# First version of the whole macaron block: two MoE half-FFN passes woven step by step around a Mamba-style mixer, with hand-placed semaphores on five engines

A Trainium2 kernel in raw Bass, reviewed for correctness before it was run.

## The reference

~~~python
import numpy as np
import jax
import jax.numpy as jnp
def _softmax(x, axis=-1):
    return jax.nn.softmax(x, axis=axis)
def _gelu(x):
    return jax.nn.gelu(x, approximate=True)
def _silu(x):
    return jax.nn.silu(x)
def _sigmoid(x):
    return jax.nn.sigmoid(x)
def _layernorm(x, axis=-1, eps=1e-05):
    m = jnp.mean(x, axis=axis, keepdims=True)
    v = jnp.var(x, axis=axis, keepdims=True)
    return (x - m) / jnp.sqrt(v + eps)
def _scatter_add(tgt, idx, src, axis=0):
    return tgt.at[idx].add(src)
def _segment_sum(src, seg, n):
    return jax.ops.segment_sum(src, seg, n)
kernel_name = 'mk_macaron_d1_jaxref_r8_c2c39a'
def setup_inputs(seed: int=0):
    np.random.seed(seed)
    _w = jnp.asarray
    def _L0_attn_setup():
        import jax, jax.numpy as jnp
        import numpy as np
        from jax import lax
        D_MODEL, D_STATE, D_CONV, EXPAND = (128, 16, 4, 2)
        D_INNER = EXPAND * D_MODEL
        DT_RANK = (D_MODEL + 15) // 16
        B, T = (4, 256)
        def _causal_depthwise_conv(xb, conv_w, conv_b):
            inp = xb.transpose(0, 2, 1)
            ker = conv_w[:, None, :]
            dn = lax.conv_dimension_numbers(inp.shape, ker.shape, ('NCH', 'OIH', 'NCH'))
            out = lax.conv_general_dilated(inp, ker, window_strides=(1,), padding=[(D_CONV - 1, 0)], dimension_numbers=dn, feature_group_count=D_INNER)
            return (out + conv_b[None, :, None]).transpose(0, 2, 1)
        key = jax.random.key(seed)
        ks = jax.random.split(key, 10)
        s = lambda fan_in: 1.0 / np.sqrt(fan_in)
        return {'x': jax.random.normal(ks[0], (B, T, D_MODEL), dtype=jnp.float32), 'in_proj_w': jax.random.normal(ks[1], (D_MODEL, 2 * D_INNER), dtype=jnp.float32) * s(D_MODEL), 'conv_w': jax.random.normal(ks[2], (D_INNER, D_CONV), dtype=jnp.float32) * s(D_CONV), 'conv_b': jax.random.normal(ks[3], (D_INNER,), dtype=jnp.float32) * 0.1, 'x_proj_w': jax.random.normal(ks[4], (D_INNER, DT_RANK + 2 * D_STATE), dtype=jnp.float32) * s(D_INNER), 'dt_proj_w': jax.random.normal(ks[5], (DT_RANK, D_INNER), dtype=jnp.float32) * s(DT_RANK), 'dt_proj_b': jax.random.normal(ks[6], (D_INNER,), dtype=jnp.float32) * 0.1, 'A_log': jax.random.normal(ks[7], (D_INNER, D_STATE), dtype=jnp.float32) * 0.5, 'D_param': jnp.ones((D_INNER,), dtype=jnp.float32), 'out_proj_w': jax.random.normal(ks[8], (D_INNER, D_MODEL), dtype=jnp.float32) * s(D_INNER)}
    _L0_attn_in = _L0_attn_setup()
    def _L0_ffn_setup():
        import jax, jax.numpy as jnp
        import numpy as np
        B, S, D, E, K = (2, 256, 128, 8, 2)
        H = 4 * D
        key = jax.random.key(seed)
        ks = jax.random.split(key, 6)
        x = jax.random.normal(ks[0], (B, S, D), dtype=jnp.float32)
        lim_g = np.sqrt(6.0 / (D + E)).astype(np.float32)
        W_gate = jax.random.uniform(ks[1], (D, E), minval=-lim_g, maxval=lim_g, dtype=jnp.float32)
        lim1 = np.sqrt(1.0 / D).astype(np.float32)
        lim2 = np.sqrt(1.0 / H).astype(np.float32)
        W1 = jax.random.uniform(ks[2], (E, D, H), minval=-lim1, maxval=lim1, dtype=jnp.float32)
        b1 = jax.random.uniform(ks[3], (E, H), minval=-lim1, maxval=lim1, dtype=jnp.float32)
        W2 = jax.random.uniform(ks[4], (E, H, D), minval=-lim2, maxval=lim2, dtype=jnp.float32)
        b2 = jax.random.uniform(ks[5], (E, D), minval=-lim2, maxval=lim2, dtype=jnp.float32)
        return {'x': x, 'W_gate': W_gate, 'W1': W1, 'b1': b1, 'W2': W2, 'b2': b2}
    _L0_ffn_in = _L0_ffn_setup()
    _d = {'L0_attn_x': _L0_attn_in['x'], 'L0_attn_in_proj_w': _L0_attn_in['in_proj_w'], 'L0_attn_conv_w': _L0_attn_in['conv_w'], 'L0_attn_conv_b': _L0_attn_in['conv_b'], 'L0_attn_x_proj_w': _L0_attn_in['x_proj_w'], 'L0_attn_dt_proj_w': _L0_attn_in['dt_proj_w'], 'L0_attn_dt_proj_b': _L0_attn_in['dt_proj_b'], 'L0_attn_A_log': _L0_attn_in['A_log'], 'L0_attn_D_param': _L0_attn_in['D_param'], 'L0_attn_out_proj_w': _L0_attn_in['out_proj_w'], 'L0_ffn_W_gate': _L0_ffn_in['W_gate'], 'L0_ffn_W1': _L0_ffn_in['W1'], 'L0_ffn_b1': _L0_ffn_in['b1'], 'L0_ffn_W2': _L0_ffn_in['W2'], 'L0_ffn_b2': _L0_ffn_in['b2']}
    _x0 = _d['L0_attn_x']
    _d['L0_attn_x'] = jax.random.normal(jax.random.fold_in(jax.random.key(seed), 1), (4, 512, 128), dtype=_x0.dtype)
    del _x0
    return _d
def reference(L0_attn_x, L0_attn_in_proj_w, L0_attn_conv_w, L0_attn_conv_b, L0_attn_x_proj_w, L0_attn_dt_proj_w, L0_attn_dt_proj_b, L0_attn_A_log, L0_attn_D_param, L0_attn_out_proj_w, L0_ffn_W_gate, L0_ffn_W1, L0_ffn_b1, L0_ffn_W2, L0_ffn_b2):
    def _L0_attn_ref(x, in_proj_w, conv_w, conv_b, x_proj_w, dt_proj_w, dt_proj_b, A_log, D_param, out_proj_w):
        import jax, jax.numpy as jnp
        import numpy as np
        from jax import lax
        D_MODEL, D_STATE, D_CONV, EXPAND = (128, 16, 4, 2)
        D_INNER = EXPAND * D_MODEL
        DT_RANK = (D_MODEL + 15) // 16
        B, T = (4, 256)
        def _causal_depthwise_conv(xb, conv_w, conv_b):
            inp = xb.transpose(0, 2, 1)
            ker = conv_w[:, None, :]
            dn = lax.conv_dimension_numbers(inp.shape, ker.shape, ('NCH', 'OIH', 'NCH'))
            out = lax.conv_general_dilated(inp, ker, window_strides=(1,), padding=[(D_CONV - 1, 0)], dimension_numbers=dn, feature_group_count=D_INNER)
            return (out + conv_b[None, :, None]).transpose(0, 2, 1)
        xz = x @ in_proj_w
        xb, z = jnp.split(xz, 2, axis=-1)
        xb = jax.nn.silu(_causal_depthwise_conv(xb, conv_w, conv_b))
        proj = xb @ x_proj_w
        dt = jax.nn.softplus(proj[..., :DT_RANK] @ dt_proj_w + dt_proj_b)
        b = proj[..., DT_RANK:DT_RANK + D_STATE]
        c = proj[..., DT_RANK + D_STATE:]
        a = -jnp.exp(A_log)
        def step(state, ts):
            u_t, dt_t, b_t, c_t = ts
            da = jnp.exp(dt_t[:, :, None] * a)
            dbu = dt_t[:, :, None] * b_t[:, None, :] * u_t[:, :, None]
            state = da * state + dbu
            y_t = jnp.einsum('bds,bs->bd', state, c_t)
            return (state, y_t)
        state0 = jnp.zeros((x.shape[0], D_INNER, D_STATE), dtype=x.dtype)
        to_t = lambda v: jnp.swapaxes(v, 0, 1)
        _, ys = lax.scan(step, state0, (to_t(xb), to_t(dt), to_t(b), to_t(c)))
        y = jnp.swapaxes(ys, 0, 1)
        y = (y + D_param * xb) * jax.nn.silu(z)
        return y @ out_proj_w
    def _L0_ffn_ref(x, W_gate, W1, b1, W2, b2):
        import jax, jax.numpy as jnp
        import numpy as np
        B, S, D, E, K = (2, 256, 128, 8, 2)
        H = 4 * D
        gate = jnp.einsum('bsd,de->bse', x, W_gate)
        kth = jax.lax.top_k(gate, K)[0][..., -1:]
        mask = jax.nn.softmax(jnp.where(gate >= kth, gate, -jnp.inf), axis=-1)
        h = jax.nn.relu(jnp.einsum('bsd,edh->bseh', x, W1) + b1)
        y = jnp.einsum('bseh,ehd->bsed', h, W2) + b2
        return (y * mask[..., None]).mean(axis=-2)
    x = L0_attn_x
    x = x + 0.5 * _L0_ffn_ref(_layernorm(x, axis=-1), L0_ffn_W_gate, L0_ffn_W1, L0_ffn_b1, L0_ffn_W2, L0_ffn_b2)
    x = x + _L0_attn_ref(_layernorm(x, axis=-1), L0_attn_in_proj_w, L0_attn_conv_w, L0_attn_conv_b, L0_attn_x_proj_w, L0_attn_dt_proj_w, L0_attn_dt_proj_b, L0_attn_A_log, L0_attn_D_param, L0_attn_out_proj_w)
    x = x + 0.5 * _L0_ffn_ref(_layernorm(x, axis=-1), L0_ffn_W_gate, L0_ffn_W1, L0_ffn_b1, L0_ffn_W2, L0_ffn_b2)
    return x
_drawn_inputs = setup_inputs
def setup_inputs(seed=0):
    import zlib
    import numpy as np
    out = dict(_drawn_inputs(seed))
    spreads = {'L0_attn_D_param': (1.0, 0.2)}
    factors = {'L0_ffn_W_gate': 3.018, 'L0_ffn_W1': 3.243, 'L0_ffn_b1': 26.881, 'L0_ffn_b2': 8.0}
    for name, (base, spread) in spreads.items():
        noise = np.random.default_rng([zlib.crc32(name.encode()), seed]).standard_normal(out[name].shape)
        drawn = base * np.exp(spread * noise) if base else spread * noise
        out[name] = jnp.asarray(drawn.astype(out[name].dtype))
    for name, factor in factors.items():
        out[name] = (out[name] * factor).astype(out[name].dtype)
    return out
~~~

## The kernel

A first version; none has passed the check yet.

The kernel keeps the residual on chip and runs FFN, selective-scan mixer and FFN for four sequences. It weaves the mixer of one sequence with FFN passes of others so that all engines stay busy. FFN up-projection and mixer in-projection use float32r hi/lo splits in three matmuls, while gating and the remaining dense projections stay in fp32. B and C rows are spread over partitions by a one-hot float32r matmul. All ordering is by counted semaphores, and every engine walks the same global list of steps.

~~~python
from contextlib import ExitStack
import concourse.bass as bass
from concourse import mybir
def macaron_kernel(nc, x, in_proj_w, conv_w, conv_b, x_proj_w, dt_proj_w, dt_proj_b, A_log, D_param,
                   out_proj_w, W_gate, W1, b1, W2, b2, ident_in, out):
    f32, f32r = mybir.dt.float32, mybir.dt.float32r
    ALU, ACT, AX = mybir.AluOpType, mybir.ActivationFunctionType, mybir.AxisListType
    P = 128
    B, T, D = x.shape
    TT = T // P
    E, _, H = W1.shape
    HT = H // P
    UNITS = E * HT
    DI = conv_w.shape[0]
    NH = DI // P
    TAPS = conv_w.shape[1]
    S = A_log.shape[1]
    R = dt_proj_w.shape[0]
    EPS = 1e-5
    FFN_SCALE = 0.5 / E
    ctx = ExitStack()
    with ctx:
        def sb(name, shape, dt=f32):
            return ctx.enter_context(nc.sbuf_tensor(name, shape, dt))
        def sem(name):
            return ctx.enter_context(nc.semaphore(name))
        ident = sb("ident", [P, P])
        w1_stage = sb("w1_stage", [P, 2, H])
        w1_hi = sb("w1_hi", [P, E, H], f32r)
        w1_lo = sb("w1_lo", [P, E, H], f32r)
        w2 = sb("w2", [P, E, HT, D])
        VECS = UNITS + 3 * NH
        vec_rows = sb("vec_rows", [VECS, P])
        vec_cols = sb("vec_cols", [P, VECS])
        b2_sb = sb("b2_sb", [E, D])
        w_gate = sb("w_gate", [P, E])
        in_stage = sb("in_stage", [P, 2 * DI])
        in_hi = sb("in_hi", [P, 2 * DI], f32r)
        in_lo = sb("in_lo", [P, 2 * DI], f32r)
        conv_sb = sb("conv_sb", [P, NH, TAPS])
        conv_half = sb("conv_half", [P, NH, TAPS])
        convb_half = sb("convb_half", [P, NH])
        xproj_sb = sb("xproj_sb", [P, NH, 2 * S + R])
        dtw_sb = sb("dtw_sb", [2 * S + R, DI])
        alog_sb = sb("alog_sb", [P, NH, S])
        aexp_sb = sb("aexp_sb", [P, NH, S])
        a_neg = sb("a_neg", [P, NH, S])
        convb_sb, dtb_sb, dskip_sb = (vec_cols[:, UNITS + i * NH:UNITS + (i + 1) * NH] for i in range(3))
        outp_sb = sb("outp_sb", [P, NH, D])
        outp_half = sb("outp_half", [P, NH, D])
        spread = sb("spread", [4 * S, 2 * S, P], f32r)
        neg_half = sb("neg_half", [P, TT])
        xres = sb("xres", [P, B, TT, D])
        f_stat = sb("f_stat", [P, TT, 6])
        f_mv = sb("f_mv", [P, TT, 2])
        f_var = sb("f_var", [P, TT])
        f_rstd = sb("f_rstd", [P, TT])
        f_norm = sb("f_norm", [P, TT, D])
        f_xT = sb("f_xT", [P, T])
        f_xhi = sb("f_xhi", [P, T], f32r)
        f_xlo = sb("f_xlo", [P, T], f32r)
        gate = sb("gate", [P, TT, E])
        top = sb("top", [P, TT, 8])
        gshift = sb("gshift", [P, TT, E])
        gkeep = sb("gkeep", [P, TT, E])
        gexp = sb("gexp", [P, TT, E])
        gsum = sb("gsum", [P, TT])
        grec = sb("grec", [P, TT])
        mask = sb("mask", [P, TT, E])
        maskT = sb("maskT", [E, T])
        mask_bc = sb("mask_bc", [P, E, T])
        NHB = 4
        hid = sb("hid", [P, NHB, T])
        y_part = sb("y_part", [P, 2, T])
        y_sum = sb("y_sum", [P, T])
        m_stat = sb("m_stat", [P, TT, 6])
        m_mv = sb("m_mv", [P, TT, 2])
        m_var = sb("m_var", [P, TT])
        m_rstd = sb("m_rstd", [P, TT])
        m_norm = sb("m_norm", [P, TT, D])
        m_xhi = sb("m_xhi", [P, T], f32r)
        m_xlo = sb("m_xlo", [P, T], f32r)
        xpad = sb("xpad", [P, NH, TAPS - 1 + T])
        zg = sb("zg", [P, NH, T])
        u = sb("u", [P, NH, T])
        bc = sb("bc", [4 * S, T], f32r)
        dt_low = sb("dt_low", [2 * S + R, T])
        dt = sb("dt", [P, NH, T])
        dtu = sb("dtu", [P, NH, T])
        decay = sb("decay", [P, 2, NH, T])
        inject = sb("inject", [P, 2, NH, T])
        state = sb("state", [P, 2, NH, T])
        read = sb("read", [P, 2, NH, T])
        y_ssm = sb("y_ssm", [P, NH, T])
        conv, dt_abs = read[:, 0], read[:, 1]
        conv_th, z_th = state[:, 0], state[:, 1]
        dt_lin = inject[:, 1]
        mask_dram = nc.dram_tensor("mask_dram", (E, T), f32).ap()
        def pb(name):
            return ctx.enter_context(nc.psum_tensor(name, [P, T], f32))
        z_ps = [pb("z_ps0"), pb("z_ps1")]
        ye_ps = [pb("ye_ps0"), pb("ye_ps1")]
        fs_ps = pb("fs_ps")
        ms_ps = pb("ms_ps")
        b_ps = pb("b_ps")
        c_ps = pb("c_ps")
        ld_x = [sem(f"ld_x{b}") for b in range(B)]
        ld_w1 = [sem(f"ld_w1_{i}") for i in range(2)]
        ld_w2 = [sem(f"ld_w2_{i}") for i in range(4)]
        ld_small = sem("ld_small")
        ld_mix = sem("ld_mix")
        w1_hi_done = sem("w1_hi_done")
        w1_lo_done = sem("w1_lo_done")
        vec_turned = sem("vec_turned")
        vec_ready = sem("vec_ready")
        const_set = sem("const_set")
        spread_set = sem("spread_set")
        mix_prep = sem("mix_prep")
        mix_exp = sem("mix_exp")
        mix_split = sem("mix_split")
        x_written = sem("x_written")
        f_ln, f_pow = sem("f_ln"), sem("f_pow")
        f_turned, f_copied, f_lo = sem("f_turned"), sem("f_copied"), sem("f_lo")
        f_gated, f_route, f_exp = sem("f_gated"), sem("f_route"), sem("f_exp")
        f_mturned, f_mcopied = sem("f_mturned"), sem("f_mcopied")
        mask_out, mask_in = sem("mask_out"), sem("mask_in")
        f_up, f_relu, f_down = sem("f_up"), sem("f_relu"), sem("f_down")
        f_scaled, f_added, f_back = sem("f_scaled"), sem("f_added"), sem("f_back")
        m_ln, m_pow = sem("m_ln"), sem("m_pow")
        m_turned, m_hi, m_lo = sem("m_turned"), sem("m_hi"), sem("m_lo")
        m_inproj, m_evac, m_conv, m_tanh = sem("m_inproj"), sem("m_evac"), sem("m_conv"), sem("m_tanh")
        m_gz, m_u, m_xproj, m_bchi, m_bclo = sem("m_gz"), sem("m_u"), sem("m_xproj"), sem("m_bchi"), sem("m_bclo")
        m_dtproj, m_soft, m_dt, m_dtu = sem("m_dtproj"), sem("m_soft"), sem("m_dt"), sem("m_dtu")
        m_B, m_C, m_decay, m_inject = sem("m_B"), sem("m_C"), sem("m_decay"), sem("m_inject")
        m_scan, m_read, m_sum = sem("m_scan"), sem("m_read"), sem("m_sum")
        m_y, m_outproj = sem("m_y"), sem("m_outproj")
        stored = sem("stored")
        F_HEAD = ["ln", "turn", "gate", "route", "mask"]
        def pass_steps(n):
            return ([("F", s, n) for s in F_HEAD] + [("F", i, n) for i in range(UNITS)]
                    + [("F", "tail", n), ("F", "epi", n)])
        M_HEAD = ["ln", "turn", "inproj", "conv", "xproj", "dtproj", "soft"]
        M_STEPS = ([("M", s, 0) for s in M_HEAD] + [("M", s, 0) for s in range(S)]
                   + [("M", "gather", 0), ("M", "epi", 0)])
        def weave(passes):
            fs = [st for n in range(passes) for st in pass_steps(n)]
            steps, done = [], 0
            for j, m in enumerate(M_STEPS):
                steps.append(m)
                upto = (j + 1) * len(fs) // len(M_STEPS)
                steps += fs[done:upto]
                done = upto
            return steps
        EVEN, ODD = weave(1), weave(2)
        LOOP_PASSES = 3
        WRITES = {}
        n_w = 0
        for name, steps in (("even", EVEN), ("odd", ODD)):
            for st in steps:
                if st[1] == "ln":
                    WRITES[(name, st)] = n_w
                if st[1] == "epi":
                    n_w += 1
        assert n_w == LOOP_PASSES + 2
        def run(step_f, step_m, fori):
            for _, st, _ in pass_steps(0):
                step_f(st, 0, 0, 0)
            for k in range(2):
                for name, steps, g0, m0 in (("even", EVEN, 1, 0), ("odd", ODD, 2, 1)):
                    for st in steps:
                        w = 1 + n_w * k + WRITES[(name, st)] if st[1] == "ln" else None
                        if st[0] == "F":
                            n = g0 + st[2]
                            step_f(st[1], n + LOOP_PASSES * k, n - k, w)
                        else:
                            step_m(st[1], m0 + 2 * k, w)
            for _, st, _ in pass_steps(0):
                step_f(st, 2 * B - 1, B - 1, 1 + 2 * n_w)
        def part(eng):
            eng.wait_ge(ld_small, 112)
        def value(eng, v):
            return v if isinstance(v, int) else eng.snap(v)
        block = ctx.enter_context(nc.Block())
        @block.sync
        def _(sp):
            xv = x.rearrange("b (t p) d -> b p t d", p=P)
            ov = out.rearrange("b (t p) d -> b p t d", p=P)
            sp.dma_start(xres[:, 0, :, :], xv[0]).then_inc(ld_x[0], 16)
            sp.dma_start(ident[:, :], ident_in).then_inc(ld_small, 16)
            sp.dma_start(w_gate[:, :], W_gate).then_inc(ld_small, 16)
            sp.dma_start(vec_rows[0:UNITS, :], b1.rearrange("e (h p) -> (e h) p", p=P)).then_inc(ld_small, 16)
            for i, v in enumerate((conv_b, dt_proj_b, D_param)):
                sp.dma_start(vec_rows[UNITS + i * NH:UNITS + (i + 1) * NH, :],
                             v.rearrange("(h p) -> h p", p=P)).then_inc(ld_small, 16)
            sp.dma_start(b2_sb[:, :], b2).then_inc(ld_small, 16)
            for e in range(E):
                if e >= 2:
                    sp.wait_ge(w1_lo_done, e - 1)
                sp.dma_start(w1_stage[:, e % 2, :], W1[e]).then_inc(ld_w1[e % 2], 16)
                if e % 2 == 1:
                    sp.dma_start(w2[:, e - 1:e + 1, :, :],
                                 W2[e - 1:e + 1].rearrange("e (h p) d -> p e h d", p=P)).then_inc(ld_w2[e // 2], 16)
            for b in range(1, B):
                sp.dma_start(xres[:, b, :, :], xv[b]).then_inc(ld_x[b], 16)
            sp.dma_start(in_stage[:, :], in_proj_w).then_inc(ld_mix, 16)
            sp.dma_start(conv_sb[:, :, :], conv_w.rearrange("(h p) k -> p h k", p=P)).then_inc(ld_mix, 16)
            xpv = x_proj_w.rearrange("(h p) r -> p h r", p=P)
            sp.dma_start(xproj_sb[:, :, 0:2 * S], xpv[:, :, R:R + 2 * S]).then_inc(ld_mix, 16)
            sp.dma_start(xproj_sb[:, :, 2 * S:], xpv[:, :, 0:R]).then_inc(ld_mix, 16)
            sp.dma_start(dtw_sb[2 * S:, :], dt_proj_w).then_inc(ld_mix, 16)
            sp.dma_start(alog_sb[:, :, :], A_log.rearrange("(h p) s -> p h s", p=P)).then_inc(ld_mix, 16)
            sp.dma_start(outp_sb[:, :, :], out_proj_w.rearrange("(h p) d -> p h d", p=P)).then_inc(ld_mix, 16)
            def step_f(st, g, b, w):
                if st != "mask":
                    return
                v = value(sp, g + 1)
                part(sp)
                sp.wait_ge(f_mcopied, v)
                sp.dma_start(mask_dram, maskT[:, :]).then_inc(mask_out, 16)
                v = value(sp, 16 * g + 16)
                part(sp)
                sp.wait_ge(mask_out, v)
                if not (isinstance(g, int) and g == 0):
                    v = value(sp, E * g)
                    part(sp)
                    sp.wait_ge(f_scaled, v)
                sp.dma_start(mask_bc[:, :, :].rearrange("p e t -> p (e t)"),
                             mask_dram.rearrange("e t -> (e t)").partition_broadcast(P)).then_inc(mask_in, 16)
            run(step_f, lambda *_: None, sp.Fori)
            for b in range(B):
                sp.wait_ge(x_written, 2 + 2 * n_w)
                sp.dma_start(ov[b], xres[:, b, :, :]).then_inc(stored, 16)
            sp.wait_ge(stored, 16 * B)
        @block.gpsimd
        def _(pool):
            nc.gpsimd.memset(neg_half[:, :], -0.5).then_inc(const_set, 1)
            nc.gpsimd.memset(xpad[:, :, 0:TAPS - 1], 0.0).then_inc(const_set, 1)
            pool.wait_ge(ld_small, 112)
            pool.wait_ge(const_set, 2)
            for r in (0, 2 * S):
                if r:
                    pool.wait_ge(spread_set, 1)
                src = ident[r:r + 2 * S, r:r + 2 * S].unsqueeze(2).to_broadcast([2 * S, 2 * S, P])
                nc.gpsimd.tensor_copy(spread[r:r + 2 * S, :, :], src).then_inc(spread_set, 1)
            pool.wait_ge(spread_set, 2)
            def step_f(st, g, b, w):
                if st == "ln":
                    pool.wait_ge(f_ln, 4 * g + 3)
                    nc.gpsimd.tensor_tensor(f_rstd[:, :], f_var[:, :], neg_half[:, :], ALU.pow).then_inc(f_pow, 1)
                if isinstance(st, int) and st % HT == 3 and st // HT >= 2:
                    add(g, st // HT - 1)
                if st == "tail":
                    add(g, E - 1)
            def add(g, e):
                pool.wait_ge(f_scaled, E * g + e + 1)
                if e >= 2:
                    pool.wait_ge(f_added, (E - 1) * g + e - 1)
                nc.gpsimd.tensor_tensor(y_sum[:, :], y_sum[:, :], y_part[:, e % 2, :], ALU.add).then_inc(f_added, 1)
            def step_m(st, m, w):
                if st == "ln":
                    pool.wait_ge(m_ln, 4 * m + 3)
                    nc.gpsimd.tensor_tensor(m_rstd[:, :], m_var[:, :], neg_half[:, :], ALU.pow).then_inc(m_pow, 1)
                if isinstance(st, int) and st >= 1:
                    pool.wait_ge(m_read, S * m + st + 1)
                    if st >= 2:
                        pool.wait_ge(m_sum, (S - 1) * m + st - 1)
                    nc.gpsimd.tensor_tensor(y_ssm[:, :, :], y_ssm[:, :, :], read[:, st % 2, :, :], ALU.add)\
                        .then_inc(m_sum, 1)
            run(step_f, step_m, pool.Fori)
        @block.scalar
        def _(act):
            for e in range(E):
                act.wait_ge(ld_w1[e % 2], 16 * (e // 2 + 1))
                nc.scalar.copy(w1_hi[:, e, :], w1_stage[:, e % 2, :]).then_inc(w1_hi_done, 1)
                if e == 0:
                    act.wait_ge(vec_turned, 1)
                    nc.scalar.copy(vec_cols[:, :], fs_ps[:, 0:VECS]).then_inc(vec_ready, 1)
            act.wait_ge(ld_mix, 112)
            nc.scalar.copy(in_hi[:, :], in_stage[:, :]).then_inc(mix_exp, 1)
            nc.scalar.activation(aexp_sb[:, :, :], alog_sb[:, :, :], ACT.Exp).then_inc(mix_exp, 1)
            def step_f(st, g, b, w):
                if st == "turn":
                    act.wait_ge(f_turned, g + 1)
                    nc.scalar.copy(f_xT[:, :], fs_ps[:, :]).then_inc(f_copied, 1)
                    nc.scalar.copy(f_xhi[:, :], fs_ps[:, :]).then_inc(f_copied, 1)
                if st == "route":
                    act.wait_ge(f_route, 8 * g + 3)
                    nc.scalar.activation(gexp[:, :, :], gshift[:, :, :], ACT.Exp).then_inc(f_exp, 1)
                if st == "mask":
                    act.wait_ge(f_mturned, g + 1)
                    nc.scalar.copy(maskT[:, :], fs_ps[0:E, :]).then_inc(f_mcopied, 1)
                if isinstance(st, int):
                    act.wait_ge(f_up, UNITS * g + st + 1)
                    if not (isinstance(g, int) and g == 0 and st < NHB):
                        act.wait_ge(f_down, UNITS * g + st - NHB + 1)
                    nc.scalar.activation(hid[:, st % NHB, :], z_ps[st % 2][:, :], ACT.Relu,
                                         bias=vec_cols[:, st:st + 1]).then_inc(f_relu, 1)
            def decays(m, s):
                if s == 0:
                    act.wait_ge(m_dt, m + 1)
                if not (isinstance(m, int) and m == 0 and s < 2):
                    if s >= 2:
                        act.wait_ge(m_scan, NH * (S * m + s - 1))
                for h in range(NH):
                    nc.scalar.activation(decay[:, s % 2, h, :], dt[:, h, :], ACT.Exp,
                                         scale=a_neg[:, h, s:s + 1]).then_inc(m_decay, 1)
            def step_m(st, m, w):
                if st == "turn":
                    act.wait_ge(m_turned, m + 1)
                    nc.scalar.copy(m_xhi[:, :], ms_ps[:, :]).then_inc(m_hi, 1)
                if st == "inproj":
                    for j in range(2 * NH):
                        ps = (b_ps, c_ps, ms_ps, b_ps)[j]
                        act.wait_ge(m_inproj, 2 * NH * m + j + 1)
                        if j < NH:
                            nc.scalar.copy(xpad[:, j, TAPS - 1:], ps[:, :]).then_inc(m_evac, 1)
                        else:
                            nc.scalar.copy(zg[:, j - NH, :], ps[:, :])
                            nc.scalar.activation(z_th[:, j - NH, :], ps[:, :], ACT.Tanh, scale=0.5)\
                                .then_inc(m_evac, 1)
                if st == "conv":
                    act.wait_ge(m_conv, NH * TAPS * m + NH * TAPS)
                    nc.scalar.activation(conv_th[:, :, :], conv[:, :, :], ACT.Tanh).then_inc(m_tanh, 1)
                if st == "xproj":
                    act.wait_ge(m_xproj, m + 1)
                    nc.scalar.copy(bc[0:2 * S, :], ms_ps[0:2 * S, :]).then_inc(m_bchi, 1)
                    nc.scalar.copy(dt_low[2 * S:, :], ms_ps[2 * S:2 * S + R, :]).then_inc(m_bchi, 1)
                if st == "dtproj":
                    for h, ps in enumerate((b_ps, c_ps)):
                        act.wait_ge(m_dtproj, NH * m + h + 1)
                        nc.scalar.activation(dt_lin[:, h, :], ps[:, :], ACT.Identity, bias=dtb_sb[:, h:h + 1])
                        nc.scalar.activation(dt_abs[:, h, :], ps[:, :], ACT.Abs, bias=dtb_sb[:, h:h + 1])\
                            .then_inc(m_soft, 1)
                    act.wait_ge(m_soft, 4 * m + 2)
                    nc.scalar.activation(dt_abs[:, :, :], dt_abs[:, :, :], ACT.Exp, scale=-1.0).then_inc(m_soft, 1)
                    act.wait_ge(m_soft, 4 * m + 3)
                    nc.scalar.activation(dt_abs[:, :, :], dt_abs[:, :, :], ACT.Ln, bias=1.0).then_inc(m_soft, 1)
                if st == "soft":
                    decays(m, 0)
                if isinstance(st, int) and st + 1 < S:
                    decays(m, st + 1)
            run(step_f, step_m, act.Fori)
        @block.tensor
        def _(pe):
            pe.wait_ge(ld_small, 112)
            nc.tensor.transpose(fs_ps[:, 0:VECS], vec_rows[:, :], ident[0:VECS, 0:VECS]).then_inc(vec_turned, 1)
            pe.wait_ge(vec_ready, 1)
            def down(g, i):
                e, ht = i // HT, i % HT
                pe.wait_ge(f_relu, UNITS * g + i + 1)
                if ht == 0 and not (isinstance(g, int) and g == 0 and e < 2):
                    pe.wait_ge(f_scaled, E * g + e - 1)
                if isinstance(g, int) and g == 0 and ht == 0 and e % 2 == 0:
                    pe.wait_ge(ld_w2[e // 2], 16)
                nc.tensor.matmul(ye_ps[e % 2][:, :], w2[:, e, ht, :], hid[:, i % NHB, :],
                                 start=(ht == 0), stop=(ht == HT - 1)).then_inc(f_down, 1)
            def step_f(st, g, b, w):
                if st == "turn":
                    pe.wait_ge(f_ln, 4 * g + 4)
                    for t in range(TT):
                        mm = nc.tensor.transpose(fs_ps[:, t * P:(t + 1) * P], f_norm[:, t, :], ident[:, :])
                    mm.then_inc(f_turned, 1)
                if st == "gate":
                    pe.wait_ge(f_copied, 2 * g + 2)
                    for t in range(TT):
                        mm = nc.tensor.matmul(fs_ps[:, t * E:(t + 1) * E], f_xT[:, t * P:(t + 1) * P], w_gate[:, :],
                                              start=True, stop=True)
                    mm.then_inc(f_gated, 1)
                if st == "mask":
                    pe.wait_ge(f_route, 8 * g + 8)
                    for t in range(TT):
                        mm = nc.tensor.transpose(fs_ps[0:E, t * P:(t + 1) * P], mask[:, t, :], ident[:, :])
                    mm.then_inc(f_mturned, 1)
                if isinstance(st, int):
                    e = st // HT
                    if st == 0:
                        pe.wait_ge(f_lo, g + 1)
                    if isinstance(g, int) and g == 0 and st % HT == 0:
                        pe.wait_ge(w1_lo_done, e + 1)
                    if not (isinstance(g, int) and g == 0 and st < 2):
                        pe.wait_ge(f_relu, UNITS * g + st - 1)
                    cols = slice((st % HT) * P, (st % HT + 1) * P)
                    for i, (w, v) in enumerate(((w1_hi, f_xhi), (w1_hi, f_xlo), (w1_lo, f_xhi))):
                        mm = nc.tensor.matmul(z_ps[st % 2][:, :], w[:, e, cols], v[:, :], start=(i == 0), stop=(i == 2))
                    mm.then_inc(f_up, 1)
                    if st >= 2:
                        down(g, st - 2)
                if st == "tail":
                    down(g, UNITS - 2)
                    down(g, UNITS - 1)
                if st == "epi":
                    pe.wait_ge(f_added, (E - 1) * g + E - 1)
                    pe.wait_ge(f_mcopied, g + 1)
                    for t in range(TT):
                        cols = slice(t * P, (t + 1) * P)
                        nc.tensor.matmul(fs_ps[:, cols], y_sum[:, cols], ident[:, :], start=True, stop=False)
                        mm = nc.tensor.matmul(fs_ps[:, cols], maskT[:, cols], b2_sb[:, :], start=False, stop=True)
                    mm.then_inc(f_back, 1)
            def spread_row(ps, j):
                return nc.tensor.matmul(ps[:, :], spread[:, j, :], bc[:, :], start=True, stop=True)
            def step_m(st, m, w):
                if st == "turn":
                    pe.wait_ge(m_ln, 4 * m + 4)
                    for t in range(TT):
                        mm = nc.tensor.transpose(ms_ps[:, t * P:(t + 1) * P], m_norm[:, t, :], ident[:, :])
                    mm.then_inc(m_turned, 1)
                if st == "inproj":
                    pe.wait_ge(m_lo, m + 1)
                    pe.wait_ge(mix_split, 1)
                    for j in range(2 * NH):
                        ps = (b_ps, c_ps, ms_ps, b_ps)[j]
                        if j == 3:
                            pe.wait_ge(m_evac, 2 * NH * m + 1)
                        cols = slice(j * P, (j + 1) * P)
                        for i, (w_, v) in enumerate(((in_hi, m_xhi), (in_hi, m_xlo), (in_lo, m_xhi))):
                            mm = nc.tensor.matmul(ps[:, :], w_[:, cols], v[:, :], start=(i == 0), stop=(i == 2))
                        mm.then_inc(m_inproj, 1)
                if st == "xproj":
                    pe.wait_ge(m_u, m + 1)
                    pe.wait_ge(m_evac, 2 * NH * m + 4)
                    for h in range(NH):
                        mm = nc.tensor.matmul(ms_ps[0:2 * S + R, :], xproj_sb[:, h, :], u[:, h, :],
                                              start=(h == 0), stop=(h == NH - 1))
                    mm.then_inc(m_xproj, 1)
                if st == "dtproj":
                    pe.wait_ge(m_bchi, 2 * m + 2)
                    for h, ps in enumerate((b_ps, c_ps)):
                        nc.tensor.matmul(ps[:, :], dtw_sb[2 * S:, h * P:(h + 1) * P], dt_low[2 * S:, :],
                                         start=True, stop=True).then_inc(m_dtproj, 1)
                if st == "soft":
                    pe.wait_ge(m_bclo, m + 1)
                    pe.wait_ge(m_soft, 4 * m + 2)
                    pe.wait_ge(spread_set, 2)
                    spread_row(b_ps, 0).then_inc(m_B, 1)
                if isinstance(st, int):
                    if st >= 1:
                        pe.wait_ge(m_read, S * m + st)
                    spread_row(c_ps, S + st).then_inc(m_C, 1)
                    if st + 1 < S:
                        pe.wait_ge(m_inject, S * m + st + 1)
                        spread_row(b_ps, st + 1).then_inc(m_B, 1)
                if st == "epi":
                    pe.wait_ge(m_y, 3 * m + 3)
                    for t in range(TT):
                        cols = slice(t * P, (t + 1) * P)
                        for h in range(NH):
                            mm = nc.tensor.matmul(ms_ps[:, cols], y_ssm[:, h, cols], outp_half[:, h, :],
                                                  start=(h == 0), stop=(h == NH - 1))
                    mm.then_inc(m_outproj, 1)
            run(step_f, step_m, pe.Fori)
        @block.vector
        def _(dve):
            for e in range(E):
                dve.wait_ge(w1_hi_done, e + 1)
                nc.vector.tensor_tensor(w1_lo[:, e, :], w1_stage[:, e % 2, :], w1_hi[:, e, :].bitcast(f32), ALU.subtract)\
                    .then_inc(w1_lo_done, 1)
            dve.wait_ge(mix_exp, 2)
            nc.vector.tensor_tensor(in_lo[:, :], in_stage[:, :], in_hi[:, :].bitcast(f32), ALU.subtract).then_inc(mix_split, 1)
            nc.vector.tensor_scalar(a_neg[:, :, :], aexp_sb[:, :, :], -1.0, None, ALU.mult).then_inc(mix_prep, 1)
            nc.vector.tensor_scalar(conv_half[:, :, :], conv_sb[:, :, :], 0.5, None, ALU.mult).then_inc(mix_prep, 1)
            nc.vector.tensor_scalar(convb_half[:, :], convb_sb[:, :], 0.5, None, ALU.mult).then_inc(mix_prep, 1)
            nc.vector.tensor_scalar(outp_half[:, :, :], outp_sb[:, :, :], 0.5, None, ALU.mult).then_inc(mix_prep, 1)
            dve.wait_ge(mix_prep, 4)
            def layer_norm(src, stat, mv, var, rstd, norm, ln, power, n):
                for t in range(TT):
                    ins = nc.vector.bn_stats(stat[:, t, :], src(t))
                ins.then_inc(ln, 1)
                v = value(dve, 4 * n + 1)
                part(dve)
                dve.wait_ge(ln, v)
                for t in range(TT):
                    ins = nc.vector.bn_aggr(mv[:, t, :], stat[:, t, :])
                ins.then_inc(ln, 1)
                dve.wait_ge(ln, 4 * n + 2)
                nc.vector.tensor_scalar(var[:, :], mv[:, :, 1], EPS, None, ALU.add).then_inc(ln, 1)
                v = value(dve, n + 1)
                part(dve)
                dve.wait_ge(power, v)
                for t in range(TT):
                    ins = nc.vector.tensor_scalar(norm[:, t, :], src(t), mv[:, t, 0:1], rstd[:, t:t + 1],
                                                  ALU.subtract, ALU.mult)
                ins.then_inc(ln, 1)
            def per_token(v, j):
                return v[:, :, j:j + 1].to_broadcast([P, TT, E])
            def scale(g, e):
                dve.wait_ge(f_down, UNITS * g + HT * (e + 1))
                if e == 0:
                    dve.wait_ge(mask_in, 16 * g + 16)
                if e >= 3:
                    dve.wait_ge(f_added, (E - 1) * g + e - 2)
                dst = y_sum[:, :] if e == 0 else y_part[:, e % 2, :]
                nc.vector.tensor_tensor(dst, ye_ps[e % 2][:, :], mask_bc[:, e, :], ALU.mult).then_inc(f_scaled, 1)
            def step_f(st, g, b, w):
                if st == "ln":
                    if isinstance(g, int) and g == 0:
                        dve.wait_ge(ld_x[0], 16)
                    else:
                        for s_ in ld_x[1:]:
                            dve.wait_ge(s_, 16)
                        v = value(dve, w)
                        part(dve)
                        dve.wait_ge(x_written, v)
                    layer_norm(lambda t: xres[:, b, t, :], f_stat, f_mv, f_var, f_rstd, f_norm, f_ln, f_pow, g)
                if st == "turn":
                    dve.wait_ge(f_copied, 2 * g + 2)
                    nc.vector.tensor_tensor(f_xlo[:, :], f_xT[:, :], f_xhi[:, :].bitcast(f32), ALU.subtract)\
                        .then_inc(f_lo, 1)
                if st == "route":
                    r = 8 * g
                    dve.wait_ge(f_gated, g + 1)
                    nc.vector.tensor_copy(gate[:, :, :], fs_ps[:, 0:TT * E].rearrange("p (t e) -> p t e", e=E))\
                        .then_inc(f_route, 1)
                    v = value(dve, r + 1)
                    part(dve)
                    dve.wait_ge(f_route, v)
                    for t in range(TT):
                        ins = nc.vector.max(top[:, t, :], gate[:, t, :])
                    ins.then_inc(f_route, 1)
                    dve.wait_ge(f_route, r + 2)
                    nc.vector.tensor_tensor(gshift[:, :, :], gate[:, :, :], per_token(top, 0), ALU.subtract).then_inc(f_route, 1)
                    nc.vector.tensor_tensor(gkeep[:, :, :], gate[:, :, :], per_token(top, 1), ALU.is_ge).then_inc(f_route, 1)
                    dve.wait_ge(f_route, r + 4)
                    dve.wait_ge(f_exp, g + 1)
                    nc.vector.tensor_tensor(gexp[:, :, :], gexp[:, :, :], gkeep[:, :, :], ALU.mult).then_inc(f_route, 1)
                    dve.wait_ge(f_route, r + 5)
                    nc.vector.tensor_reduce(gsum[:, :], gexp[:, :, :], AX.X, ALU.add).then_inc(f_route, 1)
                    dve.wait_ge(f_route, r + 6)
                    nc.vector.reciprocal(grec[:, :], gsum[:, :]).then_inc(f_route, 1)
                    dve.wait_ge(f_route, r + 7)
                    nc.vector.scalar_tensor_tensor(out=mask[:, :, :], in0=gexp[:, :, :], scalar=FFN_SCALE,
                                                   in1=grec[:, :].unsqueeze(2).to_broadcast([P, TT, E]),
                                                   op0=ALU.mult, op1=ALU.mult).then_inc(f_route, 1)
                if isinstance(st, int) and st % HT == 2 and st // HT >= 1:
                    scale(g, st // HT - 1)
                if st == "tail":
                    scale(g, E - 1)
                if st == "epi":
                    v = value(dve, g + 1)
                    part(dve)
                    dve.wait_ge(f_back, v)
                    xb = xres[:, b, :, :].rearrange("p t d -> p (t d)")
                    nc.vector.tensor_tensor(xb, fs_ps[:, :], xb, ALU.add).then_inc(x_written, 1)
            def halves(ps):
                return ps[:, :].unsqueeze(1).to_broadcast([P, NH, T])
            def inject_step(m, s):
                dve.wait_ge(m_B, S * m + s + 1)
                nc.vector.tensor_tensor(inject[:, s % 2, :, :], dtu[:, :, :], halves(b_ps), ALU.mult).then_inc(m_inject, 1)
            def step_m(st, m, w):
                if st == "ln":
                    v = value(dve, w)
                    part(dve)
                    dve.wait_ge(x_written, v)
                    layer_norm(lambda t: xres[:, m, t, :], m_stat, m_mv, m_var, m_rstd, m_norm, m_ln, m_pow, m)
                if st == "turn":
                    dve.wait_ge(m_hi, m + 1)
                    nc.vector.tensor_tensor(m_xlo[:, :], ms_ps[:, :], m_xhi[:, :].bitcast(f32), ALU.subtract)\
                        .then_inc(m_lo, 1)
                if st == "conv":
                    dve.wait_ge(m_evac, 2 * NH * m + NH)
                    dve.wait_ge(const_set, 2)
                    for k in range(TAPS):
                        for h in range(NH):
                            n = NH * k + h
                            if k == 0:
                                ins = nc.vector.tensor_scalar(conv[:, h, :], xpad[:, h, 0:T], conv_half[:, h, 0:1],
                                                              convb_half[:, h:h + 1], ALU.mult, ALU.add)
                            else:
                                dve.wait_ge(m_conv, NH * TAPS * m + n - 1)
                                ins = nc.vector.scalar_tensor_tensor(
                                    out=conv[:, h, :], in0=xpad[:, h, k:k + T], scalar=conv_half[:, h, k:k + 1],
                                    in1=conv[:, h, :], op0=ALU.mult, op1=ALU.add)
                            ins.then_inc(m_conv, 1)
                    dve.wait_ge(m_evac, 2 * NH * m + 2 * NH)
                    nc.vector.scalar_tensor_tensor(out=zg[:, :, :], in0=z_th[:, :, :], scalar=1.0, in1=zg[:, :, :],
                                                   op0=ALU.add, op1=ALU.mult).then_inc(m_gz, 1)
                    dve.wait_ge(m_tanh, m + 1)
                    nc.vector.scalar_tensor_tensor(out=u[:, :, :], in0=conv_th[:, :, :], scalar=1.0, in1=conv[:, :, :],
                                                   op0=ALU.add, op1=ALU.mult).then_inc(m_u, 1)
                if st == "xproj":
                    dve.wait_ge(m_bchi, 2 * m + 1)
                    nc.vector.tensor_tensor(bc[2 * S:4 * S, :], ms_ps[0:2 * S, :], bc[0:2 * S, :].bitcast(f32), ALU.subtract)\
                        .then_inc(m_bclo, 1)
                if st == "soft":
                    dve.wait_ge(m_soft, 4 * m + 4)
                    nc.vector.scalar_tensor_tensor(out=dt[:, :, :], in0=dt_lin[:, :, :], scalar=0.0, in1=dt_abs[:, :, :],
                                                   op0=ALU.max, op1=ALU.add).then_inc(m_dt, 1)
                    dve.wait_ge(m_dt, m + 1)
                    dve.wait_ge(m_u, m + 1)
                    nc.vector.tensor_tensor(dtu[:, :, :], dt[:, :, :], u[:, :, :], ALU.mult).then_inc(m_dtu, 1)
                    dve.wait_ge(m_dtu, m + 1)
                    inject_step(m, 0)
                if isinstance(st, int):
                    n = S * m + st
                    dve.wait_ge(m_inject, n + 1)
                    for h in range(NH):
                        dve.wait_ge(m_decay, NH * n + h + 1)
                        nc.vector.tensor_tensor_scan(state[:, st % 2, h, :], decay[:, st % 2, h, :],
                                                     inject[:, st % 2, h, :], 0.0, ALU.mult, ALU.add).then_inc(m_scan, 1)
                    if st + 1 < S:
                        inject_step(m, st + 1)
                    dve.wait_ge(m_scan, NH * n + NH)
                    dve.wait_ge(m_C, n + 1)
                    if st >= 3:
                        dve.wait_ge(m_sum, (S - 1) * m + st - 2)
                    dst = y_ssm[:, :, :] if st == 0 else read[:, st % 2, :, :]
                    nc.vector.tensor_tensor(dst, state[:, st % 2, :, :], halves(c_ps), ALU.mult).then_inc(m_read, 1)
                if st == "gather":
                    dve.wait_ge(m_sum, (S - 1) * m + S - 1)
                    for h in range(NH):
                        ins = nc.vector.scalar_tensor_tensor(out=y_ssm[:, h, :], in0=u[:, h, :], scalar=dskip_sb[:, h:h + 1],
                                                             in1=y_ssm[:, h, :], op0=ALU.mult, op1=ALU.add)
                        ins.then_inc(m_y, 1)
                    dve.wait_ge(m_y, 3 * m + 2)
                    dve.wait_ge(m_gz, m + 1)
                    nc.vector.tensor_tensor(y_ssm[:, :, :], y_ssm[:, :, :], zg[:, :, :], ALU.mult).then_inc(m_y, 1)
                if st == "epi":
                    v = value(dve, m + 1)
                    part(dve)
                    dve.wait_ge(m_outproj, v)
                    xb = xres[:, m, :, :].rearrange("p t d -> p (t d)")
                    nc.vector.tensor_tensor(xb, ms_ps[:, :], xb, ALU.add).then_inc(x_written, 1)
            run(step_f, step_m, dve.Fori)
_INS = ["L0_attn_x", "L0_attn_in_proj_w", "L0_attn_conv_w", "L0_attn_conv_b", "L0_attn_x_proj_w",
        "L0_attn_dt_proj_w", "L0_attn_dt_proj_b", "L0_attn_A_log", "L0_attn_D_param", "L0_attn_out_proj_w",
        "L0_ffn_W_gate", "L0_ffn_W1", "L0_ffn_b1", "L0_ffn_W2", "L0_ffn_b2"]
def kernel(**inputs):
    import numpy as _np
    import concourse.bacc as _bacc
    from concourse import mybir as _mybir
    from concourse.bass_utils import run_bass_kernel_spmd as _run
    nc = _bacc.Bacc("TRN2", target_bir_lowering=False, num_devices=1)
    arrays, args = {}, []
    for name in _INS:
        a = _np.ascontiguousarray(inputs[name])
        arrays[f"in_{name}_dram"] = a
        args.append(nc.dram_tensor(f"in_{name}_dram", a.shape, _mybir.dt.from_np(a.dtype), kind="ExternalInput").ap())
    ident = _np.eye(128, dtype=_np.float32)
    arrays["in_ident_dram"] = ident
    args.append(nc.dram_tensor("in_ident_dram", ident.shape, _mybir.dt.float32, kind="ExternalInput").ap())
    shape = tuple(inputs["L0_attn_x"].shape)
    args.append(nc.dram_tensor("out_0_dram", shape, _mybir.dt.float32, kind="ExternalOutput").ap())
    macaron_kernel(nc, *args)
    r = _run(nc, [arrays], core_ids=[0])
    return r.results[0]["out_0_dram"]
~~~

## The check

The check is the build for the chip, then a run in the instruction-level simulator with its race detector on. The run must end, and the outputs must be finite and agree with the reference within bounds. The ways it can end:

A. it passes
B. a data race: two accesses to the same memory (SBUF, PSUM or DRAM) that nothing orders, a PSUM bank conflict among them
C. a semaphore race: a wait that different increments can meet, or an increment or clear that is not ordered with a wait and can change what the wait sees
D. deadlock or hang: instructions wait on each other for ever, whether the build finds the cycle, the simulator stops, or the run times out
E. NaN or inf turns up in an output or on the way
F. wrong values: finite, but they differ from the reference by more than the check allows
G. a read of memory that was never written or still holds another tile's data, or an access out of bounds
H. the build refuses the kernel: no space, an operand or instruction that the hardware rules do not allow, or a check of the builder such as low-precision accumulation
I. the chip stops the program with an error

## The review, before the run

**Space.** The SBUF tiles add up to about 199,240 bytes per partition. The Trainium skill's SBUF page gives about 208 KiB usable on trn2, so they fit. Eight PSUM tensors of [128, 512] fp32 fill exactly eight banks.

**Schedule.** FFN passes g=0..7 serve sequences 0,1,2,3,0,1,2,3, and mixers 0..3 sit between them. `x_written` rises 1 (g0), 2 (M0), 3 (g1), 4 (g2), 5 (M1), 6 (g3), 7 (M2), 8 (g4), 9 (g5), 10 (M3), 11 (g6), 12 (g7). The `ln` waits come out as 1, 3, 4, 6, 8, 9 and 11. Each covers the write that it needs, and the store waits for 12.

**Deadlock.** Every wait points to an earlier global step or to an acyclic chain inside the same step. Examples:
- `scale(g, e)` at unit 4e+6 needs `down` 4e+3, which was issued at unit 4e+5.
- `inject_step(m, st + 1)` needs `m_B` from the PE in the same step, and that needs the inject of the step before.
- In the preamble, SP waits for `w1_lo_done`, which depends only on loads already issued.

**Counts per pass.** The F side has `f_ln` 4, `f_copied` 2, `f_route` 8, `f_scaled` 8, `f_added` 7 and `f_down` 32. The M side has `m_evac` 4, `m_conv` 8, `m_soft` 4, `m_inject`, `m_B`, `m_C` and `m_read` 16 each, `m_sum` 15, `m_scan` and `m_decay` 32, and `m_y` 3. All waits use the same factors.

**Shared DMA semaphores.** `ld_small` and `ld_mix` are waited on only at the full 112 (7 × 16). `ld_w1`, `mask_out` and `mask_in` never have two unordered DMAs in flight.

**Buffer reuse.**
- `hid` has four slots and waits for `down(st-4)`. `z_ps` waits for relu st-2. `ye_ps` waits for the scale of e-2.
- `y_part` at e>=3 waits for `f_added` at 7g+e-2, which is the add of e-2.
- `mask_bc` is rewritten after `f_scaled` reaches 8g. `mask_dram` is rewritten only after a chain through `scale(g-1, 0)`, which waited on `mask_in`.
- The aliases hold. `conv` and `dt_abs` in `read`, `conv_th` and `z_th` in `state`, and `dt_lin` in `inject` are all consumed before the scan loop rewrites them. Across mixers, `gather` waits for all 15 adds.
- `decay` for s<2 has no scan wait, but `m_dt` follows the previous mixer's scans on the same queue.

**Same-engine read-after-write.** The skill's VectorE page says program order alone is not enough, so each such pair needs a wait. The layer norm chain, route chain, conv taps (`n - 1` covers tap n-2), softplus, scans and `gather` all have one. The Pool adds wait on their own `f_added` or `m_sum`.

**PSUM.** `fs_ps` is strictly serial from turn through epi. In the scan loop `b_ps` and `c_ps` are refilled only after `m_inject` and `m_read`. No accumulation group shares a bank with another open group.

**Least trusted place.** In `xproj`, DVE waits `m_bchi` at `2 * m + 1` and reads `ms_ps[0:2 * S]`. Meanwhile ACT's second copy may still be reading `ms_ps[2 * S:2 * S + R]`. Both are reads of one bank, on partitions 0–31 and 32–39, so the quadrants differ. The skill's PSUM page says different quadrants of a bank do not collide. Only a detector that flags whole banks, reads included, would object.

**Layout and operands.** Partition starts of the compute operands are 0 or 32. The `bc` subtraction has one PSUM and one SBUF input, and dtproj's operands both start at 32. Every float32r matmul operand is written by a compute engine as float32r. The Pool `pow` and the float `bias=1.0` are API risks that the text cannot close.

**Uninitialised reads.** The `xpad` border is zeroed and waited for. Rows 0–31 of `dt_low` and `dtw_sb` are unwritten and never read. `spread` and `bc` are written in full.

**Numerics.** Silu as (1+tanh(x/2))·x/2 is right: the conv weights and bias are halved, and z's missing half sits in `outp_half`. Softplus is max(x,0)+ln(1+exp(-|x|)). `FFN_SCALE` = 0.5/8 covers both the half and the mean. b2 enters through `maskT`. Gating stays in fp32, so a flipped second expert is unlikely.

A 0.68, B 0.10, C 0.03, D 0.03, E 0.02, F 0.05, G 0.02, H 0.06, I 0.01

Forecast: A

## The result

The version passed the check.

## Why

The kernel is fully unrolled, because `run` passes Python integers. Every wait is therefore a fixed number that can be checked by hand, and the riskiest places close as follows.

**`xproj`, the least trusted place.** DVE waits `m_bchi` at `2 * m + 1` and reads `ms_ps[0:2 * S, :]`. ACT's second copy may still be reading `ms_ps[2 * S:2 * S + R, :]`. The partitions are 0–31 and 32–39, so the two reads share a bank but no quadrant. The Trainium skill's PSUM page (PSUM — Partial Sum Buffer) says that different quadrants of one bank may be accessed at the same time. Had the two reads shared a quadrant, two engines would have been in it with no order between them.

**B and C banks.** PE refills `b_ps` after `pe.wait_ge(m_inject, S * m + st + 1)`, which counts the inject of step st. It refills `c_ps` after `pe.wait_ge(m_read, S * m + st)`, which counts the read of st-1. One less in the `m_read` wait would let PE write `c_ps` while DVE may still read it. One less in the `m_inject` wait would do the same to `b_ps` at st 0; for st>=1 the `m_read` wait already covers it, because DVE issues the inject of st before the read of st-1.

**Decay slots.** The scan of s-2 brings `m_scan` to 2(16m + s - 1), which is what `act.wait_ge(m_scan, NH * (S * m + s - 1))` asks for. For s<2 there is no such wait. `decays(m, 0)` first waits `m_dt` at m+1, and DVE raises that only after the previous mixer's scans. The slots are covered earlier as well: in `conv` ACT waited for `m_conv` at 8m + 8, which DVE also raises after those scans. What the `m_dt` wait alone secures is the `dt` that the decays read.

**FFN rings.**
- `hid` has four slots, and ACT waits for down(st-4).
- `z_ps` waits for `f_relu` at 32g + st - 1, which is relu st-2.
- `y_part` for e>=3 waits for `f_added` at 7g + e - 2, which is the add of e-2. Asking for one less would not promise that add.

**Mask path.** SP rewrites `mask_bc` only after `f_scaled` reaches 8g. ACT rewrites `maskT` after `f_mturned`, which follows DVE's route. In DVE's program that route comes after `scale(g-1, 0)`, which waited for `mask_in`. The broadcast load was itself issued after `mask_out`, so the old `maskT` had already been read.

**Residual.** The writes come in the order g0, M0, g1, g2, M1, g3, M2, g4, g5, M3, g6, g7. The last FFN pass needs M3, which is write 10, and it waits for 11. The store waits for 12. A count in `WRITES` that is too low could let a layer norm read a row block whose update is not promised complete.

**Shared scratch.** `conv` and `dt_abs` lie in `read`, `conv_th` and `z_th` in `state`, and `dt_lin` in `inject`. Each is consumed before the scan loop reuses its slot. `gather` waits for all 15 `m_sum` increments, so the Pool has finished with `read` before the next mixer's `conv`.

**Numerics.** The hi/lo products keep hi·hi, hi·lo and lo·hi. Gating uses an unsplit fp32 `f_xT` and `w_gate`. Convolution weights and bias are halved, so `(1 + tanh) * conv` is silu. The half missing from `zg` is in `outp_half`.

The pass shows that the build accepted the Pool `pow` and `bias=1.0`, that the run ended, and that nothing was reported as a race. It does not show the size of the error, nor whether any single wait is redundant. No run with a wait removed is shown, so the slips above come from reading and were not run.

## On a chip

Not run on a chip. The skill's ScalarE page (ScalarE: Activation LUTs) reports table-based functions that are not fp32-exact, with up to 165 ULP measured for exp. The simultaneous `ms_ps` reads in separate quadrants should be clean by the PSUM page's measurements, but nothing shown tests this kernel's timing.

## The review in hindsight

The forecast was right. The deciding step was to write out the counts: the factors per pass (`f_scaled` 8, `f_added` 7, `f_down` 32, `m_sum` 15), and the order of all twelve `x_written` increments against the `ln` waits. With those numbers the irregular places, such as the missing scan wait for s<2, could be closed by a line.

The review also singled out the one pair of engines that may touch one bank without order. It separated them by quadrant, which the passing run does not contradict.

The reuse list has gaps. It never names a second write of `maskT`, `f_xhi` or `w1_stage`. Each is safe: `maskT` by the chain through `mask_in` for the DMA and by PE's program order before `f_mturned` for the `epi` matmuls, `f_xhi` by PE's program order and its `f_lo` wait before `f_turned`, and `w1_stage` by `sp.wait_ge(w1_lo_done, e - 1)`. The review did not write these out.

The two API doubts, `pow` on the Pool and `bias=1.0`, were rightly kept as a small chance for H, since the text alone could not settle them.

## What to carry to other kernels

In a hand-synchronised kernel with woven loops, write down the semaphore value that each producer reaches and compare it with the wait, for the first trip, the second trip and the change from one outer pass to the next. Where a wait is missing for the first slots, look for another semaphore that the same engine waited on and trace it back to the last user. When two engines read one PSUM bank without order, compare the 32-partition quadrants, because the PSUM page makes bank and quadrant together the unit of collision.
